# A change to a kernel

A Trainium2 kernel in Tile for eight cores. Each change is traced through the code before it is run; then its result is given, and at the end why.

## The inputs

From the reference program:

~~~python
kernel_name = 'mk_flamingo_gated_d1_seqx_r4_c52141'
~~~

The reference program's inputs, by name, type and shape, before any split over the cores:

~~~text
x: bfloat16 [8, 256, 512]
ctx_512: bfloat16 [8, 256, 128]
g_xattn: bfloat16 [1]
g_ffn: bfloat16 [1]
L0_ffn_gate_w: bfloat16 [1408, 512]
L0_ffn_up_w: bfloat16 [1408, 512]
L0_ffn_down_w: bfloat16 [512, 1408]
L0_ffn_gate_s: bfloat16 [1408]
L0_ffn_up_s: bfloat16 [1408]
L0_ffn_down_s: bfloat16 [512]
~~~

## The kernel

This version passes the check below.

~~~python
import concourse.bass as bass
from concourse import mybir
from concourse.libnrt import (
    PhysicalAddress,
    get_dma_mask_from_physical,
    logical_to_physical_core_id,
)
F32 = mybir.dt.float32
BF16 = mybir.dt.bfloat16
ALU = mybir.AluOpType
AF = mybir.ActivationFunctionType
ENG = mybir.EngineType
BRANCH = (ENG.PE, ENG.Activation, ENG.DVE, ENG.Pool, ENG.SP)
N_CORES = 8
GROUPS = [list(range(N_CORES))]
EPS = 1e-5
NT = 11
K_NORM2 = 170.0
def input_shard_spec():
    cores = ("core_a", "core_b", "hbm")
    return {
        "x": (cores, None, None),
        "ctx_512": (cores, None, None),
    }
def kernel(tc, ins, outs):
    nc = tc.nc
    x, ctx = ins["x"], ins["ctx_512"]
    gw, uw, dw = ins["L0_ffn_gate_w"], ins["L0_ffn_up_w"], ins["L0_ffn_down_w"]
    gs, us, ds = ins["L0_ffn_gate_s"], ins["L0_ffn_up_s"], ins["L0_ffn_down_s"]
    out = outs[0]
    with (
        tc.tile_pool(name="one", bufs=1) as one,
        tc.tile_pool(name="work", bufs=2) as work,
        tc.tile_pool(name="small", bufs=4) as small,
        tc.tile_pool(name="pp", bufs=3) as pp,
        tc.tile_pool(name="psc", bufs=2, space=bass.MemoryType.PSUM) as psc,
        tc.tile_pool(name="pgu", bufs=2, space=bass.MemoryType.PSUM) as pgu,
        tc.tile_pool(name="ppv", bufs=1, space=bass.MemoryType.PSUM) as ppv,
        tc.tile_pool(name="ptr", bufs=1, space=bass.MemoryType.PSUM) as ptr,
    ):
        x_sb = one.tile([128, 2, 512], BF16, name="x_sb")
        ctx_sb = one.tile([128, 2, 8, 16], BF16, name="ctx_sb")
        s_rows = one.tile([2 * NT, 128], BF16, name="s_rows")
        s_col = one.tile([128, 2 * NT], F32, name="s_col")
        h_col = one.tile([128, NT], F32, name="h_col")
        c_col = one.tile([128, NT], F32, name="c_col")
        ds_row = one.tile([128, 512], BF16, name="ds_row")
        ds_tg = one.tile([128, 512], BF16, name="ds_tg")
        g_t = one.tile([128, 4, NT * 128], BF16, name="g_t")
        u_t = one.tile([128, 4, NT * 128], BF16, name="u_t")
        d_t = one.tile([128, NT, 512], BF16, name="d_t")
        d_s = one.tile([128, NT, 512], BF16, name="d_s")
        g_in = one.tile([128, 2], BF16, name="g_in")
        tg_x = one.tile([128, 1], F32, name="tg_x")
        sq = one.tile([128, 16, 16], F32, name="sq")
        norm2 = one.tile([128, 16], F32, name="norm2")
        too_long = one.tile([128, 16], BF16, name="too_long")
        flag = one.tile([1, 1], mybir.dt.int32, name="flag")
        tg = one.tile([128, 2], F32, name="tg")
        ones = one.tile([128, 128], BF16, name="ones")
        ident = one.tile([128, 128], BF16, name="ident")
        neg_half = one.tile([128, 1], F32, name="neg_half")
        v_aug = one.tile([128, 2, 8, 17], BF16, name="v_aug")
        knat = one.tile([128, 2, 4 * 144], BF16, name="knat")
        km = one.tile([128, 4, 2, 128], BF16, name="km")
        recv = [
            one.tile([128, 8, n], BF16, name=f"recv{i}") for i, n in enumerate((512, 256, 256))
        ]
        class LayerNorm:
            def __init__(self, name, chunks):
                self.name, self.chunks = name, chunks
                self.st = small.tile([128, chunks, 6], F32, name=f"st_{name}", tag="st")
            def stats(self, i, src):
                nc.vector.bn_stats(self.st[:, i], src)
            def aggregate(self):
                self.mv = small.tile([128, 2], F32, name=f"mv_{self.name}", tag="mv")
                self.ve = small.tile([128, 1], F32, name=f"ve_{self.name}", tag="ve")
                nc.vector.bn_aggr(self.mv[:], self.st[:])
                nc.vector.tensor_scalar(self.ve[:], self.mv[:, 1:2], EPS, None, ALU.add)
            def rstd(self):
                self.rs = small.tile([128, 1], F32, name=f"rs_{self.name}", tag="rs")
                nc.gpsimd.tensor_tensor(self.rs[:], self.ve[:], neg_half[:], ALU.pow)
            def apply(self, dst, src):
                nc.vector.tensor_scalar(
                    dst, src, self.mv[:, 0:1], self.rs[:, 0:1], ALU.subtract, ALU.mult
                )
        kps, qt = {}, {}
        def keys_transposed(half):
            kps[half] = ptr.tile([128, 2, 2, 128], BF16, name=f"kps{half}", tag="tr")
            for j in range(2):
                for t in range(2):
                    lo = 128 * (2 * half + j)
                    nc.tensor.transpose(kps[half][:, j, t], knat[:, t, lo : lo + 128], ident[:])
        sc_of, p_of, pv_of, x1_of, ln_of = {}, {}, {}, {}, {}
        def unit(i):
            return i // 8, (i % 8) // 2, i % 2
        def scores(i):
            s, j, t = unit(i)
            sc_of[i] = psc.tile([128, 2, 4, 128], F32, name=f"sc{i}", tag="sc")
            for h in range(2):
                rows = slice(64 * h, 64 * (h + 1))
                nc.tensor.matmul(
                    sc_of[i][:, h], lhsT=km[rows, j, t], rhs=qt[s][rows], start=True, stop=True
                )
        def exponent(i):
            p_of[i] = pp.tile([128, 2, 4, 128], BF16, name=f"p{i}", tag="p")
            nc.scalar.activation(p_of[i][:], sc_of[i][:], AF.Exp, scale=0.25)
        def values(i):
            s, j, t = unit(i)
            hb = j // 2
            first = i % 4 == 0
            if first:
                pv_of[s, hb] = ppv.tile([128, 16, 17], F32, name=f"pv{s}{hb}", tag="pv")
            for h in range(2):
                for g in range(4):
                    nc.tensor.matmul(
                        pv_of[s, hb][:, 8 * (j % 2) + 4 * h + g], lhsT=p_of[i][:, h, g],
                        rhs=v_aug[:, t, 2 * j + h], start=first and h == 0 and g == 0,
                        stop=t == 1, skip_group_check=True,
                    )
            if i in (3, 7):
                finalize(s, hb)
        def finalize(s, hb):
            pv = pv_of[s, hb]
            if hb == 0:
                x1_of[s] = one.tile([128, 512], F32, name=f"x1_{s}")
                ln_of[s] = LayerNorm(f"f{s}", 2)
            rec = small.tile([128, 16, 1], F32, name=f"rec{s}{hb}", tag="rec")
            nc.vector.reciprocal(rec[:], pv[:, :, 16:17])
            at = work.tile([128, 16, 16], F32, name=f"at{s}{hb}", tag="at")
            nc.vector.tensor_tensor(
                at[:], pv[:, :, 0:16], rec[:].to_broadcast([128, 16, 16]), ALU.mult
            )
            cols = slice(256 * hb, 256 * (hb + 1))
            nc.vector.scalar_tensor_tensor(
                x1_of[s][:, cols], at[:].rearrange("p h d -> p (h d)"), tg_x[:],
                x_sb[:, s, cols], ALU.mult, ALU.add,
            )
            ln_of[s].stats(hb, x1_of[s][:, cols])
        def subtract_max():
            q_half = one.tile([128, 2, 2, 4, 128], BF16, name="q_half")
            nc.vector.memset(q_half[:], 0.0)
            for s in range(2):
                for h in range(2):
                    rows = slice(64 * h, 64 * (h + 1))
                    nc.vector.tensor_copy(q_half[rows, s, h], qt[s][rows])
            with tc.For_i(0, 4, name="pairs") as j:
                for s, h, g0 in [(s, h, g0) for s in range(2) for h in range(2) for g0 in (0, 2)]:
                    sn = pgu.tile([128, 2, 256], F32, name=f"sn{s}{h}{g0}", tag="gu")
                    for n in range(2):
                        nc.tensor.matmul(
                            sn[:, n], lhsT=q_half[:, s, h, g0 + n],
                            rhs=km[:, bass.ds(j, 1)].rearrange("p c t k -> p (c t k)"),
                            start=True, stop=True,
                        )
                    top = small.tile([128, 2], F32, name=f"top{s}{h}{g0}", tag="top")
                    nc.vector.tensor_reduce(
                        out=top[:], in_=sn[:], axis=mybir.AxisListType.X, op=ALU.max
                    )
                    bias = small.tile([128, 2], F32, name=f"bias{s}{h}{g0}", tag="bias")
                    nc.vector.tensor_scalar(bias[:], top[:], -0.25, None, ALU.mult)
                    pn = work.tile([128, 2, 256], BF16, name=f"pn{s}{h}{g0}", tag="pn")
                    for n in range(2):
                        nc.scalar.activation(
                            pn[:, n], sn[:, n], AF.Exp, bias=bias[:, n : n + 1], scale=0.25
                        )
                    pt_ps = pgu.tile([128, 2, 2, 128], BF16, name=f"pt_ps{s}{h}{g0}", tag="gu")
                    for n in range(2):
                        for t in range(2):
                            nc.tensor.transpose(
                                pt_ps[:, n, t], pn[:, n, 128 * t : 128 * (t + 1)], ident[:]
                            )
                    pt = work.tile([128, 2, 2, 128], BF16, name=f"pt{s}{h}{g0}", tag="pt")
                    nc.vector.tensor_copy(pt[:], pt_ps[:])
                    pv = ptr.tile([128, 2, 17], F32, name=f"pvx{s}{h}{g0}", tag="tr")
                    for n in range(2):
                        for t in range(2):
                            nc.tensor.matmul(
                                pv[:, n], lhsT=pt[:, n, t],
                                rhs=v_aug[:, t, bass.ds(2 * j + h, 1)].rearrange("p c e -> p (c e)"),
                                start=t == 0, stop=t == 1,
                            )
                    rec = small.tile([128, 2, 1], F32, name=f"recx{s}{h}{g0}", tag="recx")
                    nc.vector.reciprocal(rec[:], pv[:, :, 16:17])
                    at = work.tile([128, 2, 16], F32, name=f"atx{s}{h}{g0}", tag="atx")
                    nc.vector.tensor_tensor(
                        at[:], pv[:, :, 0:16], rec[:].to_broadcast([128, 2, 16]), ALU.mult
                    )
                    cols = x_sb[:, s, bass.ds(128 * j + (64 * h + 16 * g0), 32)]
                    nc.vector.scalar_tensor_tensor(
                        cols, at[:].rearrange("p h d -> p (h d)"), tg[:, 0:1], cols,
                        ALU.mult, ALU.add,
                    )
            for i in (12, 13):
                nc.scalar.activation(
                    sc_of[i][:].rearrange("p h g q -> p (h g q)"),
                    x_sb[:].rearrange("p s e -> p (s e)"), AF.Copy, scale=0.0,
                )
            nc.vector.memset(qt[1][:], 0.0)
            nc.vector.memset(tg_x[:], 0.0)
            nc.vector.memset(pv_of[1, 0][:], 1.0)
            for hb in range(2):
                cols = slice(256 * hb, 256 * (hb + 1))
                nc.vector.tensor_copy(x1_of[0][:, cols], x_sb[:, 0, cols])
                ln_of[0].stats(hb, x1_of[0][:, cols])
        zq = {}
        def queries_apply(s):
            zq[s] = work.tile([128, 4, 2, 4, 16], BF16, name=f"zq{s}", tag="zq")
            src = x_sb[:, s].rearrange("p (j h g d) -> p j h g d", j=4, h=2, g=4)
            dst = zq[s][:].rearrange("p g h j d -> p j h g d")
            for h in range(2):
                lns[s].apply(dst[:, :, h], src[:, :, h])
        def queries_transpose(s):
            qt[s] = one.tile([128, 4, 128], BF16, name=f"qt{s}")
            n = 2 if s == 0 else 4
            for g0 in range(0, 4, n):
                ps = pgu.tile([128, n, 128], BF16, name=f"qps{s}{g0}", tag="gu")
                for g in range(n):
                    nc.tensor.transpose(
                        ps[:, g], zq[s][:, g0 + g].rearrange("p h j d -> p (h j d)"), ident[:]
                    )
                if g0:
                    nc.scalar.copy(qt[s][:, g0 : g0 + n], ps[:])
                else:
                    nc.vector.tensor_copy(qt[s][:, g0 : g0 + n], ps[:])
        with tc.manual_schedule():
            nc.sync.dma_start(out=x_sb[:, 0], in_=x[0, 0:128, :])
            nc.scalar.dma_start(
                out=ctx_sb[:], in_=ctx[0].rearrange("(t p) (k d) -> p t k d", p=128, d=16)
            )
            nc.vector.memset(ones[:], 1.0)
            nc.vector.memset(neg_half[:], -0.5)
            nc.sync.dma_start(out=x_sb[:, 1], in_=x[0, 128:256, :])
            warm = small.tile([128, 1], F32, name="warm", tag="warm")
            nc.scalar.activation(warm[:], neg_half[:], AF.Exp)
            for i in range(3):
                lo, hi = 512 * i, min(512 * (i + 1), NT * 128)
                k0, k1 = 4 * i, min(4 * (i + 1), NT)
                nc.sync.dma_start_transpose(
                    out=d_t[:, k0:k1], in_=dw[:, 128 * k0 : 128 * k1]
                )
                for src, dst in ((gw, g_t), (uw, u_t)):
                    nc.sync.dma_start_transpose(out=dst[:, :, lo:hi], in_=src[lo:hi, :])
            nc.gpsimd.affine_select(
                out=ident[:], in_=ones[:], pattern=[[-1, 128]], compare_op=ALU.is_equal,
                fill=0.0, base=0, channel_multiplier=1,
            )
            for i, name in enumerate(("g_xattn", "g_ffn")):
                nc.gpsimd.dma_start(
                    out=g_in[:, i : i + 1],
                    in_=ins[name][:].unsqueeze(0).to_broadcast([128, 1]),
                )
            nc.gpsimd.dma_start(out=ds_row[:], in_=ds[:].unsqueeze(0).to_broadcast([128, 512]))
            for w, src in enumerate((gs, us)):
                nc.gpsimd.dma_start(
                    out=s_rows[NT * w : NT * (w + 1), :],
                    in_=src.rearrange("(k p) -> k p", p=128),
                )
            nc.vector.memset(knat[:], 0.0)
            nc.vector.memset(v_aug[:, :, :, 16:17], 1.0)
            heat = psc.tile([128, 4, 128], F32, name="heat", tag="sc")
            for i in range(6):
                nc.tensor.matmul(
                    heat[:], lhsT=ones[:], rhs=ones[:].unsqueeze(1).to_broadcast([128, 4, 128]),
                    start=True, stop=True,
                )
            lns = [LayerNorm(f"q{s}", 1) for s in range(2)]
            lns[0].stats(0, x_sb[:, 0])
            for h in range(2):
                nc.vector.tensor_copy(
                    knat[:].rearrange("p t (j e) -> p t j e", e=144)[:, :, :, 64 * h : 64 * h + 16],
                    ctx_sb[:].rearrange("p t (j h) d -> p t j h d", h=2)[:, :, :, h],
                )
            lns[0].aggregate()
            lns[0].rstd()
            nc.gpsimd.tensor_copy(v_aug[:, :, :, 0:16], ctx_sb[:])
            keys_transposed(0)
            nc.scalar.copy(km[:, 0:2], kps[0][:])
            queries_apply(0)
            queries_transpose(0)
            scores(0)
            exponent(0)
            scores(1)
            nc.scalar.activation(tg[:], g_in[:], AF.Tanh)
            nc.gpsimd.tensor_copy(tg_x[:], tg[:, 0:1])
            nc.gpsimd.tensor_tensor(
                sq[:], ctx_sb[:].rearrange("p t k d -> p (t k) d"),
                ctx_sb[:].rearrange("p t k d -> p (t k) d"), ALU.mult,
            )
            keys_transposed(1)
            lns[1].stats(0, x_sb[:, 1])
            lns[1].aggregate()
            lns[1].rstd()
            nc.vector.tensor_copy(km[:, 2:4], kps[1][:])
            queries_apply(1)
            nc.gpsimd.tensor_scalar(ds_tg[:], ds_row[:], tg[:, 1:2], None, ALU.mult)
            def scale_down(k0, k1):
                for k in range(k0, k1):
                    nc.gpsimd.tensor_tensor(d_s[:, k], d_t[:, k], ds_tg[:], ALU.mult)
            scale_down(0, 6)
            for i in range(8):
                if i:
                    exponent(i)
                if i == 7:
                    scores(9)
                    values(7)
                    continue
                scores(i + 2)
                values(i)
                if i == 2:
                    queries_transpose(1)
                if i == 4:
                    nc.vector.tensor_reduce(
                        out=norm2[:], in_=sq[:], axis=mybir.AxisListType.X, op=ALU.add
                    )
                    nc.vector.tensor_scalar(too_long[:], norm2[:], K_NORM2, None, ALU.is_gt)
                if i == 6:
                    fl_ps = ptr.tile([1, 16], F32, name="fl_ps", tag="tr")
                    nc.tensor.matmul(
                        fl_ps[:], lhsT=ones[:, 0:1], rhs=too_long[:], start=True, stop=True
                    )
                    nc.vector.tensor_reduce(
                        out=flag[:], in_=fl_ps[:], axis=mybir.AxisListType.X, op=ALU.max
                    )
                if i == 3:
                    s_ps = pgu.tile([128, 2 * NT], BF16, name="s_ps", tag="gu")
                    nc.tensor.transpose(s_ps[:], s_rows[:], ident[0 : 2 * NT, 0 : 2 * NT])
                    nc.vector.tensor_copy(s_col[:], s_ps[:])
                    nc.vector.tensor_scalar(h_col[:], s_col[:, 0:NT], 0.5, None, ALU.mult)
                    nc.vector.tensor_tensor(c_col[:], h_col[:], s_col[:, NT:], ALU.mult)
            def gate_up(w, k, b):
                return (g_t, u_t)[w][:, b, 128 * k : 128 * (k + 1)]
            groups = [(s, k, min(k + 2, NT)) for s in range(2) for k in range(0, NT, 2)]
            gu_of, zt_of, zps_of = {}, {}, {}
            hdn = [one.tile([128, NT, 128], BF16, name=f"hdn{s}") for s in range(2)]
            pieces = []
            def normalize(s):
                ln_of[s].apply_to = work.tile([128, 512], BF16, name=f"zf{s}", tag="z")
                ln_of[s].apply(ln_of[s].apply_to[:], x1_of[s][:])
            def transpose_z(s):
                pool, tag = ((ptr, "tr"), (ppv, "pv"))[s]
                ps = pool.tile([128, 4, 128], BF16, name=f"zps{s}", tag=tag)
                if s not in zt_of:
                    zt_of[s] = one.tile([128, 4, 128], BF16, name=f"zt{s}")
                for b in range(4):
                    nc.tensor.transpose(
                        ps[:, b], ln_of[s].apply_to[:, 128 * b : 128 * (b + 1)], ident[:]
                    )
                nc.vector.tensor_copy(zt_of[s][:], ps[:])
            def multiply(n, only=None, redo=False):
                s, k0, k1 = groups[n]
                pool, tag = ((pgu, "gu"), (psc, "sc"))[n in (4, 5, 8, 9)]
                if only in (None, 0) and not redo:
                    gu_of[n] = pool.tile([128, 2, 2, 128], F32, name=f"gu{n}", tag=tag)
                for k in range(k0, k1) if only is None else (k0 + only,):
                    for w in range(2):
                        for b in range(4):
                            nc.tensor.matmul(
                                gu_of[n][:, w, k - k0], lhsT=gate_up(w, k, b),
                                rhs=zt_of[s][:, b], start=b == 0, stop=b == 3,
                            )
            def gate(n):
                s, k0, k1 = groups[n]
                th = small.tile([128, 2, 128], F32, name=f"th{n}", tag="th")
                for k in range(k0, k1):
                    nc.scalar.activation(
                        th[:, k - k0], gu_of[n][:, 0, k - k0], AF.Tanh, scale=h_col[:, k : k + 1]
                    )
                w = k1 - k0
                nc.vector.scalar_tensor_tensor(
                    th[:, 0:w], th[:, 0:w], 1.0, gu_of[n][:, 0, 0:w], ALU.add, ALU.mult
                )
                for k in range(k0, k1):
                    nc.vector.scalar_tensor_tensor(
                        hdn[s][:, k], th[:, k - k0], c_col[:, k : k + 1],
                        gu_of[n][:, 1, k - k0], ALU.mult, ALU.mult,
                    )
            def project(s, lo, hi):
                pool, tag = (ppv, "pv") if s == 1 and lo == 0 else (ptr, "tr")
                yo = pool.tile([128, hi - lo], F32, name=f"yo{s}{lo}", tag=tag)
                for k in range(NT):
                    nc.tensor.matmul(
                        yo[:], lhsT=hdn[s][:, k], rhs=d_s[:, k, lo:hi],
                        start=k == 0, stop=k == NT - 1,
                    )
                o = one.tile([128, hi - lo], BF16, name=f"o{s}{lo}")
                nc.vector.tensor_tensor(o[:], yo[:], x1_of[s][:, lo:hi], ALU.add)
                pieces.append((s, lo, hi, o))
            ln_of[0].aggregate()
            ln_of[0].rstd()
            scale_down(6, 10)
            normalize(0)
            for i in range(8, 16):
                exponent(i)
                if i >= 13:
                    gate(i - 13)
                if i >= 12:
                    multiply(i - 12)
                if i + 2 < 16:
                    scores(i + 2)
                if i == 9:
                    unsafe = nc.values_load(flag[:], engines=BRANCH, min_val=0, max_val=128)
                if i == 11:
                    transpose_z(0)
                values(i)
                if i == 11:
                    with tc.If(unsafe > 0, name="long_keys"):
                        subtract_max()
                        ln_of[0].aggregate()
                        ln_of[0].rstd()
                        normalize(0)
                        transpose_z(0)
                    finalize(1, 0)
            finalize(1, 1)
            gate(3)
            multiply(4)
            ln_of[1].aggregate()
            ln_of[1].rstd()
            scale_down(10, NT)
            normalize(1)
            multiply(5)
            gate(4)
            transpose_z(1)
            gate(5)
            multiply(6)
            project(0, 0, 512)
            for n in range(6, 12):
                if n + 1 < 12:
                    multiply(n + 1)
                gate(n)
            project(1, 0, 256)
            project(1, 256, 512)
            with tc.collective(
                replica_groups=GROUPS, shared_outs=[r[:] for r in recv], sems=6
            ) as cc:
                for arm in tc.SwitchCoreId([ENG.Pool, ENG.SP, ENG.Activation], n=256):
                    r = arm.logical % N_CORES
                    base = arm.logical - r
                    par = arm.node_id_4
                    me = arm.pa.phys
                    def phys(q):
                        return logical_to_physical_core_id(base + q, par, trn_type="TRN2")
                    ph0 = phys(0)
                    pa0 = PhysicalAddress.from_phys(ph0, node_id=par)
                    groups = ((1, 4), (4, 8))
                    if r == 0:
                        cc.wait_entry_barrier(synchronizes=[t[:] for t in recv])
                    for i, (s, lo, hi, o) in enumerate(pieces):
                        if r:
                            cc.remote_dma(
                                recv[i][:, r], o[:], remote_sem=cc.sems[2 * i + (r >= 4)],
                                pid=pa0.pnc, routing_id=pa0.rid,
                                dma_engine_mask=get_dma_mask_from_physical(me, ph0),
                            )
                            continue
                        dst = out[:, 128 * s : 128 * (s + 1), lo:hi].rearrange("r p e -> p r e")
                        nc.sync.dma_start(out=dst[:, 0], in_=o[:])
                        for j, (r0, r1) in enumerate(groups):
                            total = sum(
                                get_dma_mask_from_physical(phys(q), ph0).bit_count()
                                for q in range(r0, r1)
                            )
                            cc.wait_inc(cc.sems[2 * i + j], total, acquire=[recv[i][:, r0:r1]])
                            queue = nc.scalar if i and j else nc.sync
                            queue.dma_start(out=dst[:, r0:r1], in_=recv[i][:, r0:r1])
~~~

## The check

Each version is built for the chip and then run in the instruction-level simulator with its race detector on. The run must end, and the outputs must be finite and agree with the reference within bounds. A version can fail by a data race, a semaphore race, a deadlock, NaN or inf, wrong values, a read of memory that it has not written, or a refusal by the build. The simulator fills memory that was never written with NaN and refuses most reads of bytes that still belong to an earlier tile. Tile gives a tile its slot at its first write; tiles of one tag take their slots in the order in which the code first writes them, while other ready work may be reordered; a deadlock over slots is found when the kernel is built.

## Change 1, to the kernel above

~~~diff
--- before.py
+++ after.py
@@ -35,8 +35,7 @@
         tc.tile_pool(name="pp", bufs=3) as pp,
         tc.tile_pool(name="psc", bufs=2, space=bass.MemoryType.PSUM) as psc,
         tc.tile_pool(name="pgu", bufs=2, space=bass.MemoryType.PSUM) as pgu,
-        tc.tile_pool(name="ppv", bufs=1, space=bass.MemoryType.PSUM) as ppv,
-        tc.tile_pool(name="ptr", bufs=1, space=bass.MemoryType.PSUM) as ptr,
+        tc.tile_pool(name="pm", bufs=2, space=bass.MemoryType.PSUM) as pm,
     ):
         x_sb = one.tile([128, 2, 512], BF16, name="x_sb")
         ctx_sb = one.tile([128, 2, 8, 16], BF16, name="ctx_sb")
@@ -85,8 +84,19 @@
                     dst, src, self.mv[:, 0:1], self.rs[:, 0:1], ALU.subtract, ALU.mult
                 )
         kps, qt = {}, {}
+        def bank(shape, dtype, name):
+            whole = pm.tile([128, 512 if dtype == F32 else 1024], dtype, name=name, tag="m")
+            n = 1
+            for d in shape[1:]:
+                n *= d
+            flat = whole[0 : shape[0], 0:n]
+            if len(shape) == 2:
+                return flat
+            dims = "abc"[: len(shape) - 1]
+            sizes = {d: e for d, e in zip(dims[1:], shape[2:])}
+            return flat.rearrange(f"p ({' '.join(dims)}) -> p {' '.join(dims)}", **sizes)
         def keys_transposed(half):
-            kps[half] = ptr.tile([128, 2, 2, 128], BF16, name=f"kps{half}", tag="tr")
+            kps[half] = bank([128, 2, 2, 128], BF16, f"kps{half}")
             for j in range(2):
                 for t in range(2):
                     lo = 128 * (2 * half + j)
@@ -107,36 +117,36 @@
             nc.scalar.activation(p_of[i][:], sc_of[i][:], AF.Exp, scale=0.25)
         def values(i):
             s, j, t = unit(i)
-            hb = j // 2
-            first = i % 4 == 0
-            if first:
-                pv_of[s, hb] = ppv.tile([128, 16, 17], F32, name=f"pv{s}{hb}", tag="pv")
+            if t == 0:
+                pv_of[s, j] = bank([128, 8, 17], F32, f"pv{s}{j}")
             for h in range(2):
                 for g in range(4):
                     nc.tensor.matmul(
-                        pv_of[s, hb][:, 8 * (j % 2) + 4 * h + g], lhsT=p_of[i][:, h, g],
-                        rhs=v_aug[:, t, 2 * j + h], start=first and h == 0 and g == 0,
+                        pv_of[s, j][:, 4 * h + g], lhsT=p_of[i][:, h, g],
+                        rhs=v_aug[:, t, j + 4 * h], start=t == 0 and h == 0 and g == 0,
                         stop=t == 1, skip_group_check=True,
                     )
-            if i in (3, 7):
-                finalize(s, hb)
-        def finalize(s, hb):
-            pv = pv_of[s, hb]
-            if hb == 0:
+        def pair(t, j):
+            return t.rearrange("p (h j e) -> p h j e", h=2, j=4)[:, :, j]
+        def finalize(s, j):
+            pv = pv_of[s, j]
+            if j == 0:
                 x1_of[s] = one.tile([128, 512], F32, name=f"x1_{s}")
-                ln_of[s] = LayerNorm(f"f{s}", 2)
-            rec = small.tile([128, 16, 1], F32, name=f"rec{s}{hb}", tag="rec")
+                ln_of[s] = LayerNorm(f"f{s}", 8)
+            rec = small.tile([128, 8, 1], F32, name=f"rec{s}{j}", tag="rec")
             nc.vector.reciprocal(rec[:], pv[:, :, 16:17])
-            at = work.tile([128, 16, 16], F32, name=f"at{s}{hb}", tag="at")
+            at = work.tile([128, 8, 16], F32, name=f"at{s}{j}", tag="at")
             nc.vector.tensor_tensor(
-                at[:], pv[:, :, 0:16], rec[:].to_broadcast([128, 16, 16]), ALU.mult
+                at[:], pv[:, :, 0:16], rec[:].to_broadcast([128, 8, 16]), ALU.mult
             )
-            cols = slice(256 * hb, 256 * (hb + 1))
             nc.vector.scalar_tensor_tensor(
-                x1_of[s][:, cols], at[:].rearrange("p h d -> p (h d)"), tg_x[:],
-                x_sb[:, s, cols], ALU.mult, ALU.add,
+                pair(x1_of[s][:], j), at[:].rearrange("p (h g) d -> p h (g d)", h=2), tg_x[:],
+                pair(x_sb[:, s], j), ALU.mult, ALU.add,
             )
-            ln_of[s].stats(hb, x1_of[s][:, cols])
+            pair_stats(s, j)
+        def pair_stats(s, j):
+            for h in range(2):
+                ln_of[s].stats(2 * j + h, pair(x1_of[s][:], j)[:, h])
         def subtract_max():
             q_half = one.tile([128, 2, 2, 4, 128], BF16, name="q_half")
             nc.vector.memset(q_half[:], 0.0)
@@ -144,6 +154,7 @@
                 for h in range(2):
                     rows = slice(64 * h, 64 * (h + 1))
                     nc.vector.tensor_copy(q_half[rows, s, h], qt[s][rows])
+            pv = bank([128, 2, 17], F32, "pvx")
             with tc.For_i(0, 4, name="pairs") as j:
                 for s, h, g0 in [(s, h, g0) for s in range(2) for h in range(2) for g0 in (0, 2)]:
                     sn = pgu.tile([128, 2, 256], F32, name=f"sn{s}{h}{g0}", tag="gu")
@@ -172,12 +183,11 @@
                             )
                     pt = work.tile([128, 2, 2, 128], BF16, name=f"pt{s}{h}{g0}", tag="pt")
                     nc.vector.tensor_copy(pt[:], pt_ps[:])
-                    pv = ptr.tile([128, 2, 17], F32, name=f"pvx{s}{h}{g0}", tag="tr")
                     for n in range(2):
                         for t in range(2):
                             nc.tensor.matmul(
                                 pv[:, n], lhsT=pt[:, n, t],
-                                rhs=v_aug[:, t, bass.ds(2 * j + h, 1)].rearrange("p c e -> p (c e)"),
+                                rhs=v_aug[:, t, bass.ds(j + 4 * h, 1)].rearrange("p c e -> p (c e)"),
                                 start=t == 0, stop=t == 1,
                             )
                     rec = small.tile([128, 2, 1], F32, name=f"recx{s}{h}{g0}", tag="recx")
@@ -186,30 +196,30 @@
                     nc.vector.tensor_tensor(
                         at[:], pv[:, :, 0:16], rec[:].to_broadcast([128, 2, 16]), ALU.mult
                     )
-                    cols = x_sb[:, s, bass.ds(128 * j + (64 * h + 16 * g0), 32)]
+                    cols = x_sb[:, s, bass.ds(64 * j + (256 * h + 16 * g0), 32)]
                     nc.vector.scalar_tensor_tensor(
                         cols, at[:].rearrange("p h d -> p (h d)"), tg[:, 0:1], cols,
                         ALU.mult, ALU.add,
                     )
-            for i in (12, 13):
+            for i in (11, 12):
                 nc.scalar.activation(
                     sc_of[i][:].rearrange("p h g q -> p (h g q)"),
                     x_sb[:].rearrange("p s e -> p (s e)"), AF.Copy, scale=0.0,
                 )
             nc.vector.memset(qt[1][:], 0.0)
             nc.vector.memset(tg_x[:], 0.0)
-            nc.vector.memset(pv_of[1, 0][:], 1.0)
-            for hb in range(2):
-                cols = slice(256 * hb, 256 * (hb + 1))
-                nc.vector.tensor_copy(x1_of[0][:, cols], x_sb[:, 0, cols])
-                ln_of[0].stats(hb, x1_of[0][:, cols])
+            nc.vector.memset(pv_of[1, 1], 1.0)
+            for s, pairs in ((0, range(4)), (1, range(1))):
+                for j in pairs:
+                    nc.vector.tensor_copy(pair(x1_of[s][:], j), pair(x_sb[:, s], j))
+                    pair_stats(s, j)
         zq = {}
         def queries_apply(s):
-            zq[s] = work.tile([128, 4, 2, 4, 16], BF16, name=f"zq{s}", tag="zq")
-            src = x_sb[:, s].rearrange("p (j h g d) -> p j h g d", j=4, h=2, g=4)
-            dst = zq[s][:].rearrange("p g h j d -> p j h g d")
-            for h in range(2):
-                lns[s].apply(dst[:, :, h], src[:, :, h])
+            zq[s] = work.tile([128, 4, 8, 16], BF16, name=f"zq{s}", tag="zq")
+            src = x_sb[:, s].rearrange("p (c g d) -> p c g d", c=8, g=4)
+            dst = zq[s][:].rearrange("p g c d -> p c g d")
+            for g in (slice(0, 2), slice(2, 4)) if s == 0 else (slice(0, 4),):
+                lns[s].apply(dst[:, :, g], src[:, :, g])
         def queries_transpose(s):
             qt[s] = one.tile([128, 4, 128], BF16, name=f"qt{s}")
             n = 2 if s == 0 else 4
@@ -217,12 +227,9 @@
                 ps = pgu.tile([128, n, 128], BF16, name=f"qps{s}{g0}", tag="gu")
                 for g in range(n):
                     nc.tensor.transpose(
-                        ps[:, g], zq[s][:, g0 + g].rearrange("p h j d -> p (h j d)"), ident[:]
-                    )
-                if g0:
-                    nc.scalar.copy(qt[s][:, g0 : g0 + n], ps[:])
-                else:
-                    nc.vector.tensor_copy(qt[s][:, g0 : g0 + n], ps[:])
+                        ps[:, g], zq[s][:, g0 + g].rearrange("p c d -> p (c d)"), ident[:]
+                    )
+                nc.vector.tensor_copy(qt[s][:, g0 : g0 + n], ps[:])
         with tc.manual_schedule():
             nc.sync.dma_start(out=x_sb[:, 0], in_=x[0, 0:128, :])
             nc.scalar.dma_start(
@@ -269,13 +276,14 @@
             for h in range(2):
                 nc.vector.tensor_copy(
                     knat[:].rearrange("p t (j e) -> p t j e", e=144)[:, :, :, 64 * h : 64 * h + 16],
-                    ctx_sb[:].rearrange("p t (j h) d -> p t j h d", h=2)[:, :, :, h],
+                    ctx_sb[:, :, 4 * h : 4 * h + 4],
                 )
             lns[0].aggregate()
             lns[0].rstd()
             nc.gpsimd.tensor_copy(v_aug[:, :, :, 0:16], ctx_sb[:])
-            keys_transposed(0)
-            nc.scalar.copy(km[:, 0:2], kps[0][:])
+            for half in range(2):
+                keys_transposed(half)
+                nc.scalar.copy(km[:, 2 * half : 2 * half + 2], kps[half])
             queries_apply(0)
             queries_transpose(0)
             scores(0)
@@ -287,69 +295,69 @@
                 sq[:], ctx_sb[:].rearrange("p t k d -> p (t k) d"),
                 ctx_sb[:].rearrange("p t k d -> p (t k) d"), ALU.mult,
             )
-            keys_transposed(1)
             lns[1].stats(0, x_sb[:, 1])
             lns[1].aggregate()
             lns[1].rstd()
-            nc.vector.tensor_copy(km[:, 2:4], kps[1][:])
             queries_apply(1)
             nc.gpsimd.tensor_scalar(ds_tg[:], ds_row[:], tg[:, 1:2], None, ALU.mult)
             def scale_down(k0, k1):
                 for k in range(k0, k1):
                     nc.gpsimd.tensor_tensor(d_s[:, k], d_t[:, k], ds_tg[:], ALU.mult)
-            scale_down(0, 6)
+            scale_down(0, 5)
             for i in range(8):
                 if i:
                     exponent(i)
-                if i == 7:
-                    scores(9)
-                    values(7)
-                    continue
                 scores(i + 2)
                 values(i)
+                if i % 2:
+                    finalize(*unit(i)[:2])
                 if i == 2:
                     queries_transpose(1)
-                if i == 4:
-                    nc.vector.tensor_reduce(
-                        out=norm2[:], in_=sq[:], axis=mybir.AxisListType.X, op=ALU.add
-                    )
-                    nc.vector.tensor_scalar(too_long[:], norm2[:], K_NORM2, None, ALU.is_gt)
-                if i == 6:
-                    fl_ps = ptr.tile([1, 16], F32, name="fl_ps", tag="tr")
-                    nc.tensor.matmul(
-                        fl_ps[:], lhsT=ones[:, 0:1], rhs=too_long[:], start=True, stop=True
-                    )
-                    nc.vector.tensor_reduce(
-                        out=flag[:], in_=fl_ps[:], axis=mybir.AxisListType.X, op=ALU.max
-                    )
                 if i == 3:
                     s_ps = pgu.tile([128, 2 * NT], BF16, name="s_ps", tag="gu")
                     nc.tensor.transpose(s_ps[:], s_rows[:], ident[0 : 2 * NT, 0 : 2 * NT])
                     nc.vector.tensor_copy(s_col[:], s_ps[:])
                     nc.vector.tensor_scalar(h_col[:], s_col[:, 0:NT], 0.5, None, ALU.mult)
                     nc.vector.tensor_tensor(c_col[:], h_col[:], s_col[:, NT:], ALU.mult)
+                if i == 4:
+                    nc.vector.tensor_reduce(
+                        out=norm2[:], in_=sq[:], axis=mybir.AxisListType.X, op=ALU.add
+                    )
+                    nc.vector.tensor_scalar(too_long[:], norm2[:], K_NORM2, None, ALU.is_gt)
+                if i == 6:
+                    fl_ps = pgu.tile([1, 16], F32, name="fl_ps", tag="gu")
+                    nc.tensor.matmul(
+                        fl_ps[:], lhsT=ones[:, 0:1], rhs=too_long[:], start=True, stop=True
+                    )
+                    nc.vector.tensor_reduce(
+                        out=flag[:], in_=fl_ps[:], axis=mybir.AxisListType.X, op=ALU.max
+                    )
             def gate_up(w, k, b):
                 return (g_t, u_t)[w][:, b, 128 * k : 128 * (k + 1)]
             groups = [(s, k, min(k + 2, NT)) for s in range(2) for k in range(0, NT, 2)]
-            gu_of, zt_of, zps_of = {}, {}, {}
+            gu_of, zt_of, zf_of = {}, {}, {}
             hdn = [one.tile([128, NT, 128], BF16, name=f"hdn{s}") for s in range(2)]
             pieces = []
+            halves = [slice(256 * n, 256 * (n + 1)) for n in range(2)]
             def normalize(s):
-                ln_of[s].apply_to = work.tile([128, 512], BF16, name=f"zf{s}", tag="z")
-                ln_of[s].apply(ln_of[s].apply_to[:], x1_of[s][:])
+                zf_of[s] = work.tile([128, 512], BF16, name=f"zf{s}", tag="z")
+                for cols in halves:
+                    ln_of[s].apply(zf_of[s][:, cols], x1_of[s][:, cols])
             def transpose_z(s):
-                pool, tag = ((ptr, "tr"), (ppv, "pv"))[s]
-                ps = pool.tile([128, 4, 128], BF16, name=f"zps{s}", tag=tag)
                 if s not in zt_of:
                     zt_of[s] = one.tile([128, 4, 128], BF16, name=f"zt{s}")
-                for b in range(4):
-                    nc.tensor.transpose(
-                        ps[:, b], ln_of[s].apply_to[:, 128 * b : 128 * (b + 1)], ident[:]
-                    )
-                nc.vector.tensor_copy(zt_of[s][:], ps[:])
+                for n in range(2):
+                    if s == 0:
+                        ps = pgu.tile([128, 2, 128], BF16, name=f"zps{s}{n}", tag="gu")
+                    else:
+                        ps = bank([128, 2, 128], BF16, f"zps{s}{n}")
+                    for b in range(2):
+                        lo = 128 * (2 * n + b)
+                        nc.tensor.transpose(ps[:, b], zf_of[s][:, lo : lo + 128], ident[:])
+                    nc.vector.tensor_copy(zt_of[s][:, 2 * n : 2 * n + 2], ps[:])
             def multiply(n, only=None, redo=False):
                 s, k0, k1 = groups[n]
-                pool, tag = ((pgu, "gu"), (psc, "sc"))[n in (4, 5, 8, 9)]
+                pool, tag = ((pgu, "gu"), (psc, "sc"))[n in (5, 6, 9, 10)]
                 if only in (None, 0) and not redo:
                     gu_of[n] = pool.tile([128, 2, 2, 128], F32, name=f"gu{n}", tag=tag)
                 for k in range(k0, k1) if only is None else (k0 + only,):
@@ -376,49 +384,46 @@
                         gu_of[n][:, 1, k - k0], ALU.mult, ALU.mult,
                     )
             def project(s, lo, hi):
-                pool, tag = (ppv, "pv") if s == 1 and lo == 0 else (ptr, "tr")
-                yo = pool.tile([128, hi - lo], F32, name=f"yo{s}{lo}", tag=tag)
+                yo = bank([128, hi - lo], F32, f"yo{s}{lo}")
                 for k in range(NT):
                     nc.tensor.matmul(
-                        yo[:], lhsT=hdn[s][:, k], rhs=d_s[:, k, lo:hi],
+                        yo, lhsT=hdn[s][:, k], rhs=d_s[:, k, lo:hi],
                         start=k == 0, stop=k == NT - 1,
                     )
                 o = one.tile([128, hi - lo], BF16, name=f"o{s}{lo}")
-                nc.vector.tensor_tensor(o[:], yo[:], x1_of[s][:, lo:hi], ALU.add)
+                nc.vector.tensor_tensor(o[:], yo, x1_of[s][:, lo:hi], ALU.add)
                 pieces.append((s, lo, hi, o))
             ln_of[0].aggregate()
             ln_of[0].rstd()
-            scale_down(6, 10)
+            scale_down(5, 10)
             normalize(0)
             for i in range(8, 16):
                 exponent(i)
                 if i >= 13:
                     gate(i - 13)
-                if i >= 12:
-                    multiply(i - 12)
+                if i >= 11:
+                    multiply(i - 11)
                 if i + 2 < 16:
                     scores(i + 2)
                 if i == 9:
                     unsafe = nc.values_load(flag[:], engines=BRANCH, min_val=0, max_val=128)
-                if i == 11:
+                values(i)
+                if i == 10:
                     transpose_z(0)
-                values(i)
-                if i == 11:
                     with tc.If(unsafe > 0, name="long_keys"):
                         subtract_max()
                         ln_of[0].aggregate()
                         ln_of[0].rstd()
                         normalize(0)
                         transpose_z(0)
-                    finalize(1, 0)
-            finalize(1, 1)
-            gate(3)
-            multiply(4)
+                if i % 2:
+                    finalize(*unit(i)[:2])
             ln_of[1].aggregate()
             ln_of[1].rstd()
             scale_down(10, NT)
+            gate(3)
+            multiply(5)
             normalize(1)
-            multiply(5)
             gate(4)
             transpose_z(1)
             gate(5)
~~~

### Trace

1. Hunks in order.
 - Pools: `ppv` and `ptr` (1 buffer each) become `pm`, `bufs=2`.
 - New `bank` returns a view of a 2 KiB tile, tag `m`; `kps` uses it.
 - `values`, `finalize`, `pair` and `pair_stats` work per pair j, with key head `j + 4 * h`.
 - `subtract_max`: `pvx` is taken before the loop; new v_aug and x_sb offsets; `sc_of` 11 and 12 are zeroed; `pv_of[1, 1]` is set to 1.0; `x1_of[1]` pair 0 is rewritten.
 - Queries: `zq` is [128,4,8,16]; the copies out of PSUM all go to VectorE.
 - `knat` source slice; both key halves are transposed early.
 - First loop: finalize on odd i; `fl_ps` moves to tag `gu`.
 - `normalize` and `transpose_z` run in halves; `multiply` takes psc for n in (5,6,9,10).
 - Second loop: multiply starts at 11, the branch sits at i == 10; the tail is reordered.

2. PSUM space. An `sc` tile is 2·4·128·4 = 4096 bytes, 2 banks, times 2 = 4. `gu` is 2·2·128·4 = 2048 bytes, 1 bank, times 2 = 2. `m` is 512·4 or 1024·2 = 2048 bytes, times 2 = 2. The total is 8 banks, exactly the eight available.

3. Shapes from `bank`. [128,2,2,128] gives n = 512, dims "abc", sizes b=2, c=128. [128,8,17] gives n = 136 and b=17. [128,2,17] gives 34. [128,512] F32 returns the flat 512 view. [128,2,128] BF16 gives n = 256 of 1024. Every view fits in one bank. The callers drop `[:]` in `kps[half]`, `yo` and `pv_of[1, 1]`; `pv[:, :, 16:17]` indexes the view. The shapes are consistent.

4. Do keys and queries still meet in the same row? `knat` column 144·j + 64·h + d receives ctx head 4h + j. The transposed block j starts at 128·j, so its row is 16j + 64h + d. `zq` is flattened by `(c d)`, so query head c = 4h + j is at row 16(4h+j) + d = 64h + 16j + d. For j=3, h=1: key row 48+64 = 112, and c=7 gives 112. They match. Other rows of the 64-row half are zeros from `memset(knat[:], 0.0)`.

5. `queries_apply` sizes: src slice `[:, :, 0:2]` is [128,8,2,16]; dst after the permute is the same with steps 16, 128, 1. For s=1 both are [128,8,4,16]. The two slices 0:2 and 2:4 cover all g, so `queries_transpose` reads written bytes. `zq[s][:, g0 + g]` is [128,8,16], flattened to 128.

6. Values and residual. v_aug head `j + 4 * h` matches the key head. Output slot 4h+g goes through "p (h g) d -> p h (g d)" to [128,2,64], and `pair` picks columns 256h + 64j + 16g + d. Query head c=4h+j, group g, starts at 64c + 16g, the same column. Four pairs × 2 × 64 = 512 columns, so x1 is complete after i=7 for s=0 and i=15 for s=1.

7. Accumulation bits. In `values`, start is set only for t == 0, h == 0, g == 0. The Trainium skill's PSUM page says this clears the whole bank's bits without clearing data, so the other seven columns groups at t=0 overwrite and at t=1 they add. Could another start land in that bank between values(2j) and values(2j+1)? The slot belongs to the pv tile until finalize reads it, so no. In `pvx`, n=0 finishes both t before n=1 starts, and n=0's data remains when its bits are cleared.

8. Statistics. `LayerNorm(f"f{s}", 8)` makes st [128,8,6]. `pair_stats` writes 2j and 2j+1 for j=0..3: indices 0..7, each over 64 values. All eight are written before `aggregate()`, with equal counts. Good.

9. Slots of tag `m`: kps0, kps1, pv00, pv01, pv02, pv03, pv10, pv11, (pvx), pv12, pv13, zps10, zps11, yo00, yo10, yo1256. Trip 0: pv00 needs kps0 released, and its ScalarE copy is already issued. Trip 2: pv01 was taken in kps1's slot, the copy likewise issued. Trip 10: `values(10)` takes pv11; pv10 was finalized at i=9. Inside the branch pvx needs a second slot, which pv10 left. pv12 at i=12 needs pvx's slot (or pv10's), free by then. No wait runs backward.

10. Slots of tag `gu`. qps, s_ps, fl_ps, zps00 and zps01 each have their reader immediately after. gu0 at 11, gu1 at 12; i=13 issues gate(0) before multiply(2), i=14 gate(1) before multiply(3), i=15 gate(2) before multiply(4). After the loop gate(3) frees one; gate(4) precedes multiply(7) and multiply(8) follows gate(6). gu11 follows gate(8). Never three alive.

11. Slots of tag `sc`. scores(14) follows exponent(12) and scores(15) exponent(13). multiply(5) comes after exponent(14) was issued, multiply(6) after gate(5) and exponent(15). multiply(9) precedes gate(8) with gu5 and gu6 gated; multiply(10) precedes gate(9), but gu6's slot is free. This closes without a cycle.

12. The branch at i=10. Live scores: `scores(i + 2)` has issued 12, and exponent(10) has consumed 10, so 11 and 12 are the live ones, as `for i in (11, 12)` says. Later scores 13..15 read `qt[1]` = 0. Pair 0 of s=1 was finalized at i=9, so `x1_of[1]` and its st exist and are recopied from the updated x_sb. pv11 holds values(10) and is set to 1.0; values(11) adds ones-weighted sums. The `tg_x` zero removes the result as long as it is finite: the denominator is 1+128. Columns 64j + 256h + 16g0 match step 6.

13. Is `pvx`, taken outside `For_i` and first written inside, safe? Every trip writes it by matmul before `reciprocal` reads it, and its eight uses in a trip are ordered by tracked dependences. The back edge is a full barrier. How the builder places such a slot is not printed, but nothing else claims tag `m` within the loop.

14. `transpose_z(0)` at i=10 precedes multiply(0) at i=11, and the branch rewrites zt before it. `zf_of` halves cover 512 columns; the two zps copies cover zt blocks 0..3. For s=1, `normalize(1)` follows aggregate and rstd, and transpose_z(1) comes before multiply(6), the first s=1 group (groups[6] = (1,0,2)). multiply(5) is (0,10,11), reading zt 0. `project(0,...)` follows gate(5).

15. `scale_down` ranges 0-5, 5-10, 10-11 cover all 11 blocks before `project`. `fl_ps` at i=6 follows `too_long` at i=4; the flag is loaded at i=9. The removed `keys_transposed(1)` position moved earlier, so `km[:, 2:4]` is written before scores(4).

16. Weighing: the head permutation is consistent in keys, queries, values, residual and fallback; slots rotate without a cycle. The riskiest new access is the write of pvx while pv11 is open, closed by finalize(1,0) at i=9 under `if i % 2`. The forecast is a pass.

Verdict before the run: it passes the check (chance of passing: 84 in 100).

### Result

The version passed the check.

## Why change 1 passed

A near version deadlocked:

~~~text
concourse.bass_interp.DeadlockException: Deadlock detected!
Tile pvx000_516 (needed by I-487, BassTileLoopBlock from kernel.py::157) is waiting for a slot of tag 'm' of pool 'pm' (bufs=2); only 1 of that tag's slots is held (by pv11_462), but this control-flow block can't start until as many are free as its body uses.
If the tiles on a line above must be live at the same time, raise bufs= for their tag or give some of them another tag.
Core 0, ins I-715, InstActivation from kernel.py::205 deadlocked waiting for instruction I-687, InstTensorScalarPtr from kernel.py::200 to complete in instruction I-715
[cut]
~~~

From that version to this one:

~~~diff
--- before.py
+++ after.py
@@ -155,4 +155,5 @@
                     rows = slice(64 * h, 64 * (h + 1))
                     nc.vector.tensor_copy(q_half[rows, s, h], qt[s][rows])
+            pv = bank([128, 2, 17], F32, "pvx")
             with tc.For_i(0, 4, name="pairs") as j:
                 for s, h, g0 in [(s, h, g0) for s in range(2) for h in range(2) for g0 in (0, 2)]:
@@ -183,5 +184,4 @@
                     pt = work.tile([128, 2, 2, 128], BF16, name=f"pt{s}{h}{g0}", tag="pt")
                     nc.vector.tensor_copy(pt[:], pt_ps[:])
-                    pv = bank([128, 2, 17], F32, f"pvx{s}{h}{g0}")
                     for n in range(2):
                         for t in range(2):
~~~

The tightest place is the loop in `subtract_max`. When it starts at i == 10, `pv11` is live: `values(10)` has written it, and `nc.vector.memset(pv_of[1, 1], 1.0)` and `values(11)` still use it. It holds one of the two slots of tag `m`, and `finalize(1, 0)` at i = 9 has released the other.

The rule comes from the message: a control-flow block "can't start until as many are free as its body uses". The near version called `bank` inside the body, so each trip made eight tiles, `pvx000` and its successors, in tag `m`. The message prints no count, but one of the two slots was free and the block still could not start, so the body's demand was more than one slot: with `bufs=2`, both. `pv11` could not go before the memset that follows the loop, so the block waited for ever.

Here `pv = bank([128, 2, 17], F32, "pvx")` stands before `tc.For_i`. All eight uses per trip share one tile, so one slot is enough. Each use's matmuls come before its `reciprocal` and `tensor_tensor` reads, and Tile orders the next use's writes after those reads.

The kernel before the change also made these tiles inside the loop, but in `ptr`, tag `tr`, while the open `pv` tile sat in `ppv`, tag `pv`. The near version's failure was found before any program existed, and the simulator pass settles nothing about the chip.

The trace in hindsight. The forecast was right. Steps 9 and 13 decided it: step 9 gives `pvx` the slot that `pv10` left beside a live `pv11`, and step 13 notes one tile outside `For_i` with eight uses per trip. 

Step 16 is incomplete. It says the access is "closed by finalize(1,0) at i=9", but the near version differs only in where `bank` is called, so it has that call too and still deadlocked. What also closes it is the single `pvx` tile made before the loop.

Step 13 left open how the builder places such a slot ("not printed"). The result settles that one slot beside `pv11` suffices for this build.

To carry over. When pools or tags are merged, count, for each control-flow block, the slots of the tag that its body uses plus those held by other tiles live across the block, which its body does not use, and compare the sum with `bufs`. A tile made anew for each use inside a loop can demand more slots than one made before the loop and reused.
